# A change to a kernel

A Trainium2 kernel in raw Bass for eight cores. Each change is traced through the code before it is run; then its result is given, and at the end why.

## The inputs

The reference program's inputs, by name, type and shape, before any split over the cores:

~~~text
x: float32 [8, 256, 128]
ctx_1024: float32 [8, 256, 128]
g_xattn: float32 [2]
g_ffn: float32 [2]
L0_xattn_WK: float32 [128, 128]
L0_xattn_WV: float32 [128, 128]
L0_xattn_WQ: float32 [128, 128]
L0_ffn_w_gate: float32 [512, 128]
L0_ffn_w_up: float32 [512, 128]
L0_ffn_w_down: float32 [128, 512]
L1_xattn_Wq: float32 [128, 128]
L1_xattn_Wkv: float32 [128, 256]
L1_ffn_norm_w: float32 [128]
L1_ffn_wq: float32 [128, 2048]
L1_ffn_keys: float32 [8, 32, 2, 128]
L1_ffn_expert_down: float32 [1024, 128]
L1_ffn_expert_up: float32 [1024, 128]
~~~

## The kernel

This version passes the check below. Parts that the changes do not touch are left out, as marked.

~~~python
from contextlib import ExitStack
import numpy as np
import concourse.bass as bass
from concourse import mybir
F32 = mybir.dt.float32
BF16 = mybir.dt.bfloat16
ALU = mybir.AluOpType
ACT = mybir.ActivationFunctionType
AX = mybir.AxisListType
CORES = 8
P = 128
ROUND = 1.5 * 2.0 ** 23
NEG = -1.0e30
LN_EPS = 1e-5
RMS_EPS = 1e-5
SLACK = 2.0 ** -22
# ... lines 17 to 24 stand in the diff
                  Wq, Wkv, norm_w, wq, keys, expert_down, expert_up, out):
    SEQ, D = x.shape
    T = SEQ // P
    INNER = w_gate.shape[0]
    IC = INNER // P
    HEADS, NK = keys.shape[0], keys.shape[1]
    NE = NK * NK
    EC = NE // P
    HP = HEADS * 2
    PK = 2 * NK
    SIMW = HEADS * PK
    SCALE = 1.0 / float(np.sqrt(D))
    UNITS = T * HEADS
# ... lines 38 to 45 stand in the diff
    NC = NF + NK
    pe_units = [u for u in range(UNITS) if u not in POOL_UNITS]
    chosen = lambda u: SELECTS.index(u) + 1
# ... lines 49 to 51 left out
    with ExitStack() as stack:
        def sb(name, shape, dt=F32):
            return stack.enter_context(nc.sbuf_tensor(name, shape, dt))
        def sem(name):
            return stack.enter_context(nc.semaphore(name))
        ring = [stack.enter_context(nc.psum_tensor(f"ring{i}", [P, NE], F32)) for i in range(2)]
        summed = stack.enter_context(nc.psum_tensor("summed", [P, EC, P], F32))
        work = stack.enter_context(nc.psum_tensor("work", [P, NE], F32))
        bank = [work[:, i * 512:(i + 1) * 512] for i in range(2)]
# ... lines 61 to 68 stand in the diff
        minus_identb = sb("minus_identb", [P, P], BF16)
        ones = sb("ones", [P, P])
        centre = sb("centre", [P, P])
        causal = sb("causal", [P, P], BF16)
        pick_hm = sb("pick_hm", [P, NE], BF16)
        pick_lo = sb("pick_lo", [P, 2, NE], BF16)
# ... lines 75 to 89 left out
        norm_col = sb("norm_col", [P, 1])
# ... lines 91 to 97 left out
        downT = sb("downT", [P, NE])
        up = sb("up", [P, EC, P])
# ... lines 100 to 108 left out
        xs = sb("xs", [P, T, P])
        stats = sb("stats", [P, T, 6])
        mv = sb("mv", [P, T, 2])
        var_eps = sb("var_eps", [P, T])
        rstd = sb("rstd", [P, T])
        xhat = sb("xhat", [P, T, P])
        ctxT = sb("ctxT", [P, SEQ])
        xhatT = sb("xhatT", [P, SEQ])
        xsT = sb("xsT", [P, 2, SEQ])
        kqT = sb("kqT", [P, SEQ])
# ... lines 119 to 124 left out
        gate_rstd = sb("gate_rstd", [P, T])
        probs = sb("probs", [P, T, SEQ])
        probsT = sb("probsT", [P, T, T, P])
# ... lines 128 to 136 stand in the diff
        step = sb("step", [P, T])
        adeq_inv = sb("adeq_inv", [P, T])
        step_down = sb("step_down", [P, T])
        adeq = sb("adeq", [P, 3, T])
        hqT = sb("hqT", [P, SEQ], BF16)
        silu = sb("silu", [P, T, INNER])
        hh = sb("hh", [P, T, INNER])
        hhT = sb("hhT", [P, T, IC, P], BF16)
        xnT = sb("xnT", [P, SEQ])
        hidden = sb("hidden", [P, EC, SEQ])
# ... lines 147 to 153 stand in the diff
        second9 = sb("second9", [P, T, HEADS, 9])
        tail2 = sb("tail2", [P, T, HEADS, NK])
        top_half = sb("top_half", [P, T, HEADS])
        near2 = sb("near2", [P, T, HEADS, 2])
# ... lines 158 to 163 stand in the diff
            "x_in", "ctx_in", "wq0_in", "wk0_in", "v0_in", "kv1_in", "wq1_in", "gates_landed", "gate_in", "up_w_in",
            "down_w_in"))
        keys_landed, experts_in, norm_in, up_in, y_out = map(sem, (
            "keys_landed", "experts_in", "norm_in", "up_in", "y_out"))
        wq_landed = [sem("wq_low_landed"), sem("wq_high_landed")]
        pick_parts, norm_ready = map(sem, ("pick_parts", "norm_ready"))
        pool_const, dve_const, pick_const, gates_mm, gates_ready, w_turned, w_inT_ready, w_qk_mm = map(sem, (
            "pool_const", "dve_const", "pick_const", "gates_mm", "gates_ready", "w_turned", "w_inT_ready", "w_qk_mm"))
        w_qk_ready, abs_summed, abs_mm, w_mean_ready, w_inv_ready, w_rounded, tern_ready, tern_turned = map(sem, (
            "w_qk_ready", "abs_summed", "abs_mm", "w_mean_ready", "w_inv_ready", "w_rounded", "tern_ready",
            "tern_turned"))
        ternT_ready, c_down_ready, keys_turned, keysT_ready, wq_turned, wqT_ready, down_turned = map(sem, (
            "ternT_ready", "c_down_ready", "keys_turned", "keysT_ready", "wq_turned", "wqT_ready", "down_turned"))
        downT_ready, keys_folded, w_folded_ready, w_sim_mm, w_sim_ready = map(sem, (
            "downT_ready", "keys_folded", "w_folded_ready", "w_sim_mm", "w_sim_ready"))
        ln_stats, ln_aggr, ln_eps_added, rstd_ready, xhat_ready, ctx_turned, ctxT_ready, v_mm, v_ready = map(sem, (
            "ln_stats", "ln_aggr", "ln_eps_added", "rstd_ready", "xhat_ready", "ctx_turned", "ctxT_ready", "v_mm",
            "v_ready"))
        xhat_turned, xhatT_ready, kq_mm, kqT_ready, scores_mm, max_found, probs_ready, probs_turned = map(sem, (
            "xhat_turned", "xhatT_ready", "kq_mm", "kqT_ready", "scores_mm", "max_found", "probs_ready",
            "probs_turned"))
        probsT_ready, pv_mm, rinv_ready, rgate_ready, res_ready, centred, amax_ready, floor_sq_ready = map(sem, (
            "probsT_ready", "pv_mm", "rinv_ready", "rgate_ready", "res_ready", "centred", "amax_ready",
            "floor_sq_ready"))
        floor_ready, unit_ready, unit_inv_ready, step_ready, adeq_ready, adeq_inv_ready, floor_up_ready = map(sem, (
            "floor_ready", "unit_ready", "unit_inv_ready", "step_ready", "adeq_ready", "adeq_inv_ready",
# ... lines 190 to 200 stand in the diff
        hidden_mm, hidden_ready, top8_found, tail_ready, cand_ready, tail_added, first_done, first_removed = map(sem, (
            "hidden_mm", "hidden_ready", "top8_found", "tail_ready", "cand_ready", "tail_added", "first_done",
            "first_removed"))
        second_done, top_half_ready, slack_ready, near_ready, theta_ready, pairs_mm, pairs_read, pool_pairs, selected = map(sem, (
            "second_done", "top_half_ready", "slack_ready", "near_ready", "theta_ready", "pairs_mm", "pairs_read", "pool_pairs",
            "selected"))
        head_summed, gw_ready = map(sem, (
            "head_summed", "gw_ready"))
        out_mm, y_ready = map(sem, (
            "out_mm", "y_ready"))
# ... lines 211 to 213 left out
        def flat(t):
            return t.rearrange("p a b -> p (a b)")
        @block.sync
        def _(sp):
# ... lines 218 to 223 left out
            for i, gt in enumerate((g_xattn, g_ffn)):
                sp.dma_start(gates_in[0:1, 2 * i:2 * i + 2], gt.unsqueeze(0)).then_inc(gates_landed, 16)
            sp.dma_start(norm_row[:], norm_w.unsqueeze(0)).then_inc(norm_in, 16)
# ... lines 227 to 230 left out
            for j in range(2):
                sp.dma_start(wq_in[:, j * NE:(j + 1) * NE], wq[:, j * NE:(j + 1) * NE]).then_inc(wq_landed[j], 16)
            sp.dma_start(down_in[:], expert_down.rearrange("(c p) d -> p c d", p=P)).then_inc(experts_in, 16)
            sp.dma_start(up[:], expert_up.rearrange("(c p) d -> p c d", p=P)).then_inc(up_in, 16)
            for t in range(T):
                sp.wait_ge(y_ready, t + 1)
# ... lines 237 to 239 left out
        def _(pool):
            tt = nc.gpsimd.tensor_tensor
            nc.gpsimd.memset(ident[:], 0.0).then_inc(pool_const, 1)
            nc.gpsimd.memset(mhalf[:], -0.5).then_inc(pool_const, 1)
            nc.gpsimd.memset(identb[:], 0.0).then_inc(pool_const, 1)
# ... lines 245 to 252 stand in the diff
            nc.gpsimd.affine_select(out=causal[:], in_=causal[:], compare_op=ALU.is_ge, fill=NEG, base=0,
                                    pattern=[[-1, P]], channel_multiplier=1).then_inc(pool_const, 1)
            def rstd_of(nth):
                pool.wait_ge(ln_eps_added, nth + 1 if nth < 2 else T + 3)
                tt(rstd[:], var_eps[:], mhalf[:], ALU.pow).then_inc(rstd_ready, 1)
            def rstd_of_tile(t):
                pool.wait_ge(ln_eps_added, t + 3)
                tt(rstd[:, t:t + 1], var_eps[:, t:t + 1], mhalf[:, t:t + 1], ALU.pow).then_inc(rstd_ready, 1)
            def pick_rows():
                pool.wait_ge(pick_parts, 5)
                pool.wait_ge(xhat_ready, 1)
# ... lines 264 to 274 stand in the diff
            def candidates(t):
                s1 = sim[:, t, :].rearrange("p (h q k) -> p h q k", q=2, k=NK)[:, :, 0, :]
                tv = top8[:, t].rearrange("p (h q) r -> p h q r", q=2)
                pool.wait_ge(sim_ready, SIM_PARTS[t][-1])
                pool.wait_ge(top8_found, 2 * t + 2)
                last = tt(cand[:, t, :, 0:NK], s1, tv[:, :, 1, 0:1].broadcast_to([P, HEADS, NK]), ALU.add)
                at = NK
                for a, b, c in GRID:
                    shape = [P, HEADS, b - a, c - 1]
                    n = (b - a) * (c - 1)
                    last = tt(cand[:, t, :, at:at + n].rearrange("p h (a c) -> p h a c", c=c - 1),
                              tv[:, :, 1, 1:c].unsqueeze(2).broadcast_to(shape),
                              tv[:, :, 0, a:b].unsqueeze(3).broadcast_to(shape), ALU.add)
                    at += n
                last.then_inc(cand_ready, 1)
            def tail_candidates(t):
                tv = top8[:, t].rearrange("p (h q) r -> p h q r", q=2)
                pool.wait_ge(tail_ready, 2 * t + 2)
                tt(cand[:, t, :, NF:NC], tail2[:, t], tv[:, :, 0, 0:1].broadcast_to([P, HEADS, NK]),
                   ALU.add).then_inc(tail_added, 1)
            def pairs(u):
                t, h = divmod(u, HEADS)
                half = sim[:, t, h * PK:(h + 1) * PK].rearrange("p (q k) -> p q k", q=2)
                tt(weight[:, u, :].rearrange("p (i j) -> p i j", j=NK),
                   half[:, 0, :].unsqueeze(2).broadcast_to([P, NK, NK]),
                   half[:, 1, :].unsqueeze(1).broadcast_to([P, NK, NK]), ALU.add).then_inc(pool_pairs, 1)
            rstd_of(0)
            pick_rows()
            pool.wait_ge(floor_sq_ready, 1)
            tt(floor[:, 0, :], floor_sq[:], half[:], ALU.pow).then_inc(floor_ready, 1)
# ... lines 305 to 325 stand in the diff
            def keep_warm(times, to):
                for _ in range(times):
                    mm(to, warm_in[:], warm_in[:], start=True, stop=True, skip_group_check=True)
            spare_sum = summed[:, 7, :]
            spare_value = ring[1][:, 512:512 + P]
            spare_fold = bank[0][:, 384:512]
            def fold(layer):
                pe.wait_ge(w_inT_ready, layer + 1)
                mm(ring[1][:, layer * P:(layer + 1) * P], w_inT[:, 2 * layer, :], w_inT[:, 2 * layer + 1, :],
# ... lines 335 to 340 left out
            def turn_xhat():
                pe.wait_ge(xhat_ready, 1)
# ... lines 343 to 345 left out
            def turn_xs(layer, t):
                pe.wait_ge(res_ready, (layer + 1) * T + t + 1)
                turn(ring[0][:, t * 512:t * 512 + P], xs[:, t, :], ident[:]).then_inc(xs_turned, 1)
            def project(layer):
                pe.wait_ge(w_qk_ready, 1)
                pe.wait_ge(xhatT_ready, 1)
                mm(ring[0][:, 512:512 + SEQ], w_qk[:, 0, :], xhatT[:], start=True, stop=True).then_inc(kq_mm, 1)
            def project_tile(t):
                pe.wait_ge(w_qk_ready, 2)
                pe.wait_ge(xsT_ready, t + 1)
                mm(ring[0][:, t * 512 + P:t * 512 + 2 * P], w_qk[:, 1, :], xsT[:, 0, t * P:(t + 1) * P],
                   start=True, stop=True).then_inc(kq_mm, 1)
            def scores(q):
# ... lines 359 to 361 left out
                mm(scored[0][q][:, q * P:n], identb[:], causal[:], start=False, stop=True).then_inc(scores_mm, 1)
# ... lines 363 to 396 left out
            def gate_and_up(t):
                for i, done in ((0, gate_mm), (1, up_mm)):
                    if t == 0:
                        pe.wait_ge(ternT_ready, i + 1)
                    mm(ring[t][:, i * INNER:(i + 1) * INNER], hqT[:, t * P:(t + 1) * P], ffn_ternT[:, i, :],
                       start=True, stop=True).then_inc(done, 1)
            def turn_hidden(t):
                pe.wait_ge(hh_rounded, t + 1)
# ... lines 405 to 407 left out
                last.then_inc(hh_turned, 1)
            def contract(t):
                pe.wait_ge(silu_ready, T)
                pe.wait_ge(hhT_ready, t + 1)
                for c in range(IC):
                    last = mm(ring[1][:, t * 512:t * 512 + P], hhT[:, t, c, :],
                              ffn_ternT[:, 2, c * P:(c + 1) * P], start=(c == 0), stop=(c == IC - 1))
                last.then_inc(down_mm, 1)
            def turn_down(j):
                pe.wait_ge(experts_in, 16)
                for i in range(4):
                    last = turn(summed[:, 4 * j + i, :], down_in[:, 4 * j + i, :], ident[:])
# ... lines 420 to 426 stand in the diff
            pe.wait_ge(wq0_in, 16)
            turn(bank[0][:, P:2 * P], w_in[:, 1, :], ident[:]).then_inc(w_turned, 1)
            pe.wait_ge(ctx_in, 16)
            for t in range(T):
                last = turn(bank[1][:, t * P:(t + 1) * P], cin[:, t, :], ident[:])
            last.then_inc(ctx_turned, 1)
            keep_warm(6, spare_sum)
            fold(0)
            keep_warm(8, spare_sum)
# ... lines 436 to 447 left out
            mm(ring[0][:, 4:5], norm_row[0:1, :], ones[0:1, 0:1], start=True, stop=True).then_inc(gates_mm, 1)
            pe.wait_ge(abs_summed, 2)
            mm(ring[1][:, 0:2], ones[:], w_abs[:, 0:2], start=True, stop=True).then_inc(abs_mm, 1)
# ... lines 451 to 455 left out
            turn(ring[0][:, 512 + P:512 + 2 * P], w_kv1[:, 0:P], ident[:]).then_inc(w_turned, 1)
# ... lines 457 to 515 left out
            mm(ring[1][:, 512:512 + SIMW], centre[:], w_folded[:], start=True, stop=True).then_inc(w_sim_mm, 1)
# ... lines 517 to 521 left out
            keep_warm(10, spare_fold)
            turn_xs(1, 0)
            turn_probs(1, 1)
# ... lines 525 to 665 stand in the diff
        @block.scalar
        def _(act):
            cp = lambda o, i: nc.scalar.activation(o, i, ACT.Copy)
            def load_table(function):
                nc.scalar.activation(table_probe[:], minus_round[:], function)
# ... lines 671 to 673 left out
            load_table(ACT.Exp)
            def fold(layer):
                act.wait_ge(w_qk_mm, layer + 1)
                nc.scalar.activation(w_qk[:, layer, :], ring[1][:, layer * P:(layer + 1) * P], ACT.Copy,
                                     scale=SCALE).then_inc(w_qk_ready, 1)
            def turned_xhat():
                act.wait_ge(xhat_turned, 1)
                cp(xhatT[:], ring[0][:, 0:SEQ]).then_inc(xhatT_ready, 1)
            def turned_xs(layer, t):
                act.wait_ge(xs_turned, layer * T + t + 1)
                cp(xsT[:, layer, t * P:(t + 1) * P], ring[0][:, t * 512:t * 512 + P]).then_inc(xsT_ready, 1)
            def project(layer):
                act.wait_ge(kq_mm, 1)
                cp(kqT[:], ring[0][:, 512:512 + SEQ]).then_inc(kqT_ready, 1)
            def project_tile(t):
                act.wait_ge(kq_mm, t + 2)
                cp(kqT[:, t * P:(t + 1) * P], ring[0][:, t * 512 + P:t * 512 + 2 * P]).then_inc(kqT_ready, 1)
            def values(layer):
                act.wait_ge(v_mm, layer + 1)
                cp(flat(v[:, layer]), ring[1][:, 512 + layer * SEQ:512 + (layer + 1) * SEQ]).then_inc(v_ready, 1)
            def exponential(layer, q):
                width = len(key_tiles(layer, q)) * P
                if layer == 0:
                    act.wait_ge(max_found, q + 1)
                    nc.scalar.activation(probs[:, q, 0:width], scored[layer][q][:, 0:width], ACT.Exp,
                                         bias=nmax[:, q:q + 1], accum_out=rowsum[:, q:q + 1]).then_inc(probs_ready, 1)
                else:
                    act.wait_ge(max_scaled, q + 1)
                    nc.scalar.activation(probs[:, q, 0:width], scored[layer][q][:, 0:width], ACT.Exp,
                                         bias=nmax_scaled[:, q:q + 1], scale=rstd[:, q:q + 1],
# ... lines 704 to 708 left out
            def ternary(i, ps):
                act.wait_ge(tern_turned, i + 1)
                nc.scalar.activation(ffn_ternT[:, i, :], ps, ACT.Identity,
                                     bias=minus_round[:, 0:1]).then_inc(ternT_ready, 1)
# ... lines 713 to 715 left out
            def silu_of(t):
                act.wait_ge(gate_mm, t + 1)
                nc.scalar.activation(silu[:, t, :], ring[t][:, 0:INNER], ACT.Silu,
                                     scale=adeq[:, 0, t:t + 1]).then_inc(silu_ready, 1)
# ... lines 720 to 733 left out
            cp(norm_col[:], ring[0][:, 4:5]).then_inc(norm_ready, 1)
            act.wait_ge(w_turned, 2)
            cp(flat(w_inT[:, 2:4, :]), ring[0][:, 512:512 + SEQ]).then_inc(w_inT_ready, 1)
# ... lines 737 to 742 left out
            cp(keysT[:].rearrange("p a q d -> p (a q d)"), bank[1]).then_inc(keysT_ready, 1)
            turned_wq(0, flat(summed[:]))
            turned_wq(1, ring[1][:])
            def turned_down(j):
                act.wait_ge(down_turned, j + 1)
                cp(downT[:, j * 512:(j + 1) * 512], flat(summed[:, 4 * j:4 * j + 4, :])).then_inc(downT_ready, 1)
# ... lines 749 to 755 left out
            act.wait_ge(hh_turned, 1)
            nc.scalar.activation(flat(hhT[:, 0]), ring[0][:, 0:512], ACT.Identity,
                                 bias=minus_round[:, 0:1]).then_inc(hhT_ready, 1)
            turned_xs(0, 0)
            project_tile(0)
            act.wait_ge(keys_folded, EC)
            nc.scalar.activation(w_folded[:], bank[0], ACT.Copy, scale=norm_col[:, 0:1]).then_inc(w_folded_ready, 1)
            turned_xs(0, 1)
            exponential(1, 0)
            project_tile(1)
            turned_probs(1, 0)
# ... lines 767 to 776 stand in the diff
                        act.wait_ge(sim_mm, j + 1)
                        cp(sim[:, 0, j * SIMW // 2:(j + 1) * SIMW // 2], first_sim[:, j]).then_inc(sim_ready, 1)
# ... lines 779 to 849 stand in the diff
            tsc = nc.vector.tensor_scalar
            stt = nc.vector.scalar_tensor_tensor
            nc.vector.memset(ones[:], 1.0).then_inc(dve_const, 1)
# ... lines 853 to 859 stand in the diff
            nc.vector.tensor_reduce(pick_half[:], ident[:].rearrange("p (a q k) -> p q a k", a=2, q=2), AX.XY,
                                    ALU.add).then_inc(pick_parts, 1)
            nc.vector.tensor_reduce(pick_low[:], ident[:].rearrange("p (a k) -> p a k", a=2), AX.X,
# ... lines 863 to 867 left out
            def statistics(nth):
                dve.wait_ge(ln_stats, (nth + 1) * T)
                carry(nth)
                for t in range(T):
                    nc.vector.bn_aggr(mv[:, t, :], stats[:, t, :]).then_inc(ln_aggr, 1)
                dve.wait_ge(ln_aggr, (nth + 1) * T)
                if nth == 3:
                    tsc(var_eps[:], mv[:, :, 1], 1.0 + RMS_EPS, LN_EPS * RMS_EPS, ALU.mult,
                        ALU.add).then_inc(ln_eps_added, 1)
                else:
                    if nth == 1:
                        tsc(floor_sq[:], mv[:, :, 1], MIN_STEP ** 2, MIN_STEP ** 2 * LN_EPS, ALU.mult,
                            ALU.add).then_inc(floor_sq_ready, 1)
                    tsc(var_eps[:], mv[:, :, 1], LN_EPS, None, ALU.add).then_inc(ln_eps_added, 1)
            def normalise(nth, src):
                dve.wait_ge(rstd_ready, nth + 1)
                for t in range(T):
                    i = tsc(xhat[:, t, :], src[:, t, :], mv[:, t, 0:1], rstd[:, t:t + 1], ALU.subtract, ALU.mult)
                i.then_inc(xhat_ready, 1)
            def statistics_of_tile(t):
                dve.wait_ge(ln_stats, 2 * T + t + 1)
                nc.vector.bn_aggr(mv[:, t, :], stats[:, t, :]).then_inc(ln_aggr, 1)
                dve.wait_ge(ln_aggr, 2 * T + t + 1)
                tsc(var_eps[:, t:t + 1], mv[:, t, 1:2], LN_EPS, None, ALU.add).then_inc(ln_eps_added, 1)
# ... lines 892 to 1112 left out
            def threshold(t):
                dve.wait_ge(near_ready, t + 1)
                nc.vector.tensor_reduce(theta[:, t, :], near2[:, t], AX.X, ALU.max).then_inc(theta_ready, 1)
            def select(u):
# ... lines 1117 to 1151 stand in the diff
            first_round(0, 0)
            first_round(0, 1)
            without_first(0, 0)
            without_first(0, 1)
            second_round(0, 0)
# ... lines 1157 to 1163 stand in the diff
            first_round(1, 0)
            first_round(1, 1)
            without_first(1, 0)
# ... lines 1167 to 1180 stand in the diff
            finish(1)
_TOKENS = ['x', 'ctx_1024']
_WEIGHTS = ['g_xattn', 'g_ffn', 'L0_xattn_WK', 'L0_xattn_WV', 'L0_xattn_WQ', 'L0_ffn_w_gate',
# ... lines 1184 to 1203 left out
~~~

## The check

Each version is built for the chip and then run in the instruction-level simulator with its race detector on. The run must end, and the outputs must be finite and agree with the reference within bounds. A version can fail by a data race, a semaphore race, a deadlock, NaN or inf, wrong values, a read of memory that it has not written, or a refusal by the build. The simulator fills memory that was never written with NaN and refuses most reads of bytes that still belong to an earlier tile.

## Change 1, to the kernel above

~~~diff
--- before.py
+++ after.py
@@ -17,8 +17,10 @@
 QMAX = 127.0
 MIN_MAX = 1e-5
 MIN_STEP = MIN_MAX / QMAX
-POOL_UNITS = (0, 1, 8, 9, 10, 11)
-SELECTS = (2, 3, 4, 5, 6, 7, 0, 1) + tuple(range(8, 16))
+POOL_UNITS = (0, 1, 2, 3, 8, 9)
+MASKED = (2, 3, 8, 9)
+SELECTS = (0, 1, 4, 5, 6, 7, 10, 11, 12, 13, 14, 15)
+SUM_ORDER = ((0, 1, 4, 5, 6, 7, 2, 3), (10, 11, 8, 12, 13, 9, 14, 15))
 WARM_START = 22
 WARM_WEIGHTS = 6
 def flamingo_core(nc, x, ctx_1024, g_xattn, g_ffn, WK, WV, WQ, w_gate, w_up, w_down,
@@ -38,8 +40,9 @@
     HALF = HEADS // 2
     heads = lambda j: range(j * HALF, (j + 1) * HALF)
     SIM_PARTS = ((1, 2), (3, 3))
-    SPLIT_PARTS = ((0, 1), (1,))
-    SLOTS = HALF + HALF // 2
+    SPLIT_FROM = (4, 2)
+    SPLIT = [HEADS - n for n in SPLIT_FROM]
+    SLOTS = max(SPLIT) + max(SPLIT) // 2
     LN_COUNT = 4
     GRID = [(0, 1, 8), (1, 2, 8), (2, 4, 5), (4, 8, 3)]
     NF = NK + sum((b - a) * (c - 1) for a, b, c in GRID)
@@ -61,8 +64,12 @@
         scored = [bank, [bank[1], ring[1][:, 0:512]]]
         first_sim = work.rearrange("p (b c) -> p b c", b=2)[:, :, 0:SIMW // 2]
         second_sim = ring[1][:, 0:SIMW]
-        second_half = ring[1][:, SIMW // 2:SIMW]
-        slots = [ring[0][:], work[:], ring[1][:]]
+        flat_summed = summed.rearrange("p c t -> p (c t)")
+        rest = [bank[1][:, 0:SIMW // 2], ring[1][:, SPLIT_FROM[1] * PK:SIMW]]
+        turned_xn = ring[1][:, 512:512 + SEQ]
+        slots = {4: work[:], 5: ring[1][:], 6: ring[0][:], 7: work[:], 10: ring[1][:], 11: ring[0][:],
+                 12: flat_summed, 13: ring[1][:], 14: ring[0][:], 15: flat_summed}
+        projected = [work[:, 0:P], ring[0][:, 0:P]]
         sums = [summed, work.rearrange("p (c t) -> p c t", t=P)]
         ident = sb("ident", [P, P])
         identb = sb("identb", [P, P], BF16)
@@ -128,9 +135,6 @@
         amax = sb("amax", [P, T])
         floor_sq = sb("floor_sq", [P, T])
         half = sb("half", [P, T])
-        minus_one = sb("minus_one", [P, T])
-        minus_rstd = sb("minus_rstd", [P, T])
-        offset = sb("offset", [P, T])
         floor = sb("floor", [P, 2, T])
         unit = sb("unit", [P, 2, T])
         unit_inv = sb("unit_inv", [P, 2, T])
@@ -147,7 +151,7 @@
         sim = sb("sim", [P, T, SIMW])
         sim_hm = sb("sim_hm", [P, T, HEADS, 2, PK], BF16)
         sim_lo = sb("sim_lo", [P, T, HEADS, PK], BF16)
-        splitT = sb("splitT", [P, T, 2, SLOTS, P], BF16)
+        splitT = sb("splitT", [P, T, SLOTS, P], BF16)
         top8 = sb("top8", [P, T, HP, 8])
         cand = sb("cand", [P, T, HEADS, NC])
         first8 = sb("first8", [P, T, HEADS, 8])
@@ -158,6 +162,8 @@
         theta = sb("theta", [P, T, HEADS])
         warm_in = sb("warm_in", [P, P], BF16)
         weight = sb("weight", [P, UNITS, NE])
+        mask = sb("mask", [P, 2, NE])
+        minus_theta = sb("minus_theta", [P, HEADS])
         gw = sb("gw", [P, T, EC, P])
         y = sb("y", [P, T, P])
         x_in, ctx_in, wq0_in, wk0_in, v0_in, kv1_in, wq1_in, gates_landed, gate_in, up_w_in, down_w_in = map(sem, (
@@ -190,11 +196,13 @@
             "floor_up_ready"))
         step_down_ready, hq_rounded, hq_turned, hqT_ready, gate_mm, up_mm, silu_ready, hh_ready = map(sem, (
             "step_down_ready", "hq_rounded", "hq_turned", "hqT_ready", "gate_mm", "up_mm", "silu_ready", "hh_ready"))
-        hh_rounded, hh_turned, hhT_ready, down_mm, xs_turned, xsT_ready, max_scaled, minus_rstd_ready = map(sem, (
+        hh_rounded, hh_turned, hhT_ready, down_mm, xs_turned, xsT_ready, max_scaled, xn_centred = map(sem, (
             "hh_rounded", "hh_turned", "hhT_ready", "down_mm", "xs_turned", "xsT_ready", "max_scaled",
-            "minus_rstd_ready"))
-        offset_ready, gate_rstd_ready, xn_turned, xnT_ready = map(sem, (
-            "offset_ready", "gate_rstd_ready", "xn_turned", "xnT_ready"))
+            "xn_centred"))
+        gate_rstd_ready, xn_turned, xnT_ready = map(sem, (
+            "gate_rstd_ready", "xn_turned", "xnT_ready"))
+        minus_theta_ready, mask_above, mask_ready, pool_selected = map(sem, (
+            "minus_theta_ready", "mask_above", "mask_ready", "pool_selected"))
         sim_mm, sim_hi_ready, sim_ready, rest_mm, mid_ready, low_mm, lo_ready, split_turned, splitT_ready = map(sem, (
             "sim_mm", "sim_hi_ready", "sim_ready", "rest_mm", "mid_ready", "low_mm", "lo_ready", "split_turned",
             "splitT_ready"))
@@ -245,8 +253,7 @@
             nc.gpsimd.memset(causal[:], 0.0).then_inc(pool_const, 1)
             nc.gpsimd.memset(minus_identb[:], 0.0).then_inc(pool_const, 1)
             nc.gpsimd.memset(half[:], 0.5).then_inc(pool_const, 1)
-            nc.gpsimd.memset(minus_one[:], -1.0).then_inc(pool_const, 1)
-            pool.wait_ge(pool_const, 7)
+            pool.wait_ge(pool_const, 6)
             for t, value in ((ident, 1.0), (identb, 1.0), (minus_identb, -1.0)):
                 nc.gpsimd.affine_select(out=t[:], in_=t[:], compare_op=ALU.not_equal, fill=value, base=0,
                                         pattern=[[-1, P]], channel_multiplier=1).then_inc(pool_const, 1)
@@ -264,11 +271,11 @@
                 tt(pick_hm[:].rearrange("p (i j) -> p i j", j=NK),
                    pick_one[:, 0, :].unsqueeze(2).broadcast_to([P, NK, NK]),
                    pick_one[:, 1, :].unsqueeze(1).broadcast_to([P, NK, NK]), ALU.add).then_inc(pick_const, 1)
-            def norm_offset():
+            def normalise():
                 pool.wait_ge(rstd_ready, T + 3)
-                tt(minus_rstd[:], rstd[:], minus_one[:], ALU.mult).then_inc(minus_rstd_ready, 1)
-                pool.wait_ge(minus_rstd_ready, 1)
-                tt(offset[:], mv[:, :, 0], minus_rstd[:], ALU.mult).then_inc(offset_ready, 1)
+                tt(xhat[:], xs[:], mv[:, :, 0:1].broadcast_to([P, T, P]), ALU.subtract).then_inc(xn_centred, 1)
+                pool.wait_ge(xn_centred, 1)
+                tt(xhat[:], xhat[:], rstd[:].unsqueeze(2).broadcast_to([P, T, P]), ALU.mult).then_inc(xhat_ready, 1)
             def gate_scale():
                 pool.wait_ge(gates_ready, 1)
                 tt(gate_rstd[:], rstd[:], gates[:, 3:4].broadcast_to([P, T]), ALU.mult).then_inc(gate_rstd_ready, 1)
@@ -305,21 +312,27 @@
             rstd_of(1)
             for t in range(T):
                 rstd_of_tile(t)
+            def masked(u):
+                n = MASKED.index(u)
+                pool.wait_ge(mask_ready, n + 1)
+                tt(weight[:, u, :], weight[:, u, :], mask[:, n % 2, :], ALU.mult).then_inc(pool_selected, 1)
             candidates(0)
+            rstd_of(3)
+            normalise()
             tail_candidates(0)
-            rstd_of(3)
-            norm_offset()
-            gate_scale()
             pairs(0)
             pairs(1)
-            pool.wait_ge(sim_ready, SIM_PARTS[1][0])
+            candidates(1)
+            gate_scale()
+            pairs(2)
+            pairs(3)
+            masked(2)
+            tail_candidates(1)
+            masked(3)
             pairs(8)
             pairs(9)
-            candidates(1)
-            pairs(10)
-            pool.wait_ge(selected, HEADS)
-            pairs(11)
-            tail_candidates(1)
+            masked(8)
+            masked(9)
         @block.tensor
         def _(pe):
             mm, turn = nc.tensor.matmul, nc.tensor.transpose
@@ -420,7 +433,7 @@
                 last.then_inc(down_turned, 1)
             pe.wait_ge(dve_const, 3)
             keep_warm(WARM_START, spare_sum)
-            pe.wait_ge(pool_const, 11)
+            pe.wait_ge(pool_const, 10)
             pe.wait_ge(wk0_in, 16)
             turn(bank[0][:, 0:P], w_in[:, 0, :], ident[:])
             keep_warm(4, spare_sum)
@@ -525,141 +538,129 @@
             pe.wait_ge(w_sim_ready, 1)
             keep_warm(5, spare_fold)
             pe.wait_ge(xsT_ready, T + 1)
+            def less(t, part, ready, done):
+                pe.wait_ge(ready, t + 1)
+                mm(rest[t], minus_identb[:], part[:, SPLIT_FROM[t]:HEADS, :], start=False, stop=True,
+                   skip_group_check=True).then_inc(done, 1)
+            def turn_split(t):
+                pe.wait_ge(lo_ready, t + 1)
+                sT = flat_summed.bitcast(BF16)
+                for i in range(SPLIT[t]):
+                    turn(sT[:, i * P:(i + 1) * P],
+                         sim_hm[:, t, SPLIT_FROM[t] + i, :, :].rearrange("p a s -> p (a s)"), identb[:])
+                for i in range(SPLIT[t] // 2):
+                    h, slot = SPLIT_FROM[t] + 2 * i, SPLIT[t] + i
+                    last = turn(sT[:, slot * P:(slot + 1) * P],
+                                sim_lo[:, t, h:h + 2, :].rearrange("p a s -> p (a s)"), identb[:])
+                last.then_inc(split_turned, 1)
+            def pairs(u):
+                t, h = divmod(u, HEADS)
+                i = h - SPLIT_FROM[t]
+                s = slots[u]
+                pe.wait_ge(splitT_ready, t + 1)
+                for k in range(NE // 512):
+                    mm(s[:, k * 512:(k + 1) * 512], splitT[:, t, i, :], pick_hm[:, k * 512:(k + 1) * 512],
+                       start=True, stop=False)
+                for k in range(NE // 512):
+                    last = mm(s[:, k * 512:(k + 1) * 512], splitT[:, t, SPLIT[t] + i // 2, :],
+                              pick_lo[:, h % 2, k * 512:(k + 1) * 512], start=False, stop=True)
+                last.then_inc(pairs_mm, 1)
+            def sum_head(u):
+                t = u // HEADS
+                at = SUM_ORDER[t].index(u)
+                if u in MASKED:
+                    pe.wait_ge(pool_selected, MASKED.index(u) + 1)
+                else:
+                    pe.wait_ge(selected, chosen(u))
+                for c in range(EC):
+                    last = mm(sums[t][:, c, :], weight[:, u, c * P:(c + 1) * P], ident[:],
+                              start=(at == 0 and c % 4 == 0), stop=(at == HEADS - 1 and c % 4 == 3),
+                              is_transpose=True, skip_group_check=True)
+                    if u == UNITS - 1 and c == EC // 2 - 1:
+                        last.then_inc(head_summed, 1)
+                        pe.wait_ge(selected, len(SELECTS) + 1)
+                last.then_inc(head_summed, 1)
+            def project_out(t):
+                for c in range(EC):
+                    if c % 2 == 0:
+                        pe.wait_ge(gw_ready, 1 if t == 0 else 2 + c // 2)
+                    last = mm(projected[t], gw[:, t, c, :], up[:, c, :], start=(c == 0), stop=(c == EC - 1))
+                last.then_inc(out_mm, 1)
+            def turn_xn():
+                pe.wait_ge(xhat_ready, 2)
+                for t in range(T):
+                    last = turn(turned_xn[:, t * P:(t + 1) * P], xhat[:, t, :], ident[:])
+                last.then_inc(xn_turned, 1)
+            def hidden_units(n):
+                if n == 0:
+                    pe.wait_ge(xnT_ready, 1)
+                elif n >= 2:
+                    pe.wait_ge(hidden_ready, n - 1)
+                for k in range(2):
+                    c = 2 * n + k
+                    at = n % 2 * 512 + k * SEQ
+                    last = mm(ring[0][:, at:at + SEQ], downT[:, c * P:(c + 1) * P], xnT[:], start=True, stop=True)
+                last.then_inc(hidden_mm, 1)
             for j in range(2):
                 mm(first_sim[:, j], xsT[:, 1, 0:P], w_sim[:, j * SIMW // 2:(j + 1) * SIMW // 2], start=True,
                    stop=True).then_inc(sim_mm, 1)
             attend(1, 1)
-            keep_warm(13, spare_value)
+            less(0, sim_hm[:, 0, :, 0, :], sim_hi_ready, rest_mm)
+            keep_warm(10, spare_value)
             turn_xs(1, 1)
-            keep_warm(7, spare_value)
+            less(0, sim_hm[:, 0, :, 1, :], mid_ready, low_mm)
+            keep_warm(5, spare_value)
             pe.wait_ge(xsT_ready, T + 2)
             mm(second_sim, xsT[:, 1, P:2 * P], w_sim[:], start=True, stop=True).then_inc(sim_mm, 1)
-            def less(t, part, ready, done):
-                pe.wait_ge(ready, t + 1)
-                if t == 0:
-                    for j in range(2):
-                        last = mm(first_sim[:, j], minus_identb[:], part[:, j * HALF:(j + 1) * HALF, :], start=False,
-                                  stop=True,
-                                  skip_group_check=True)
-                else:
-                    last = mm(second_half, minus_identb[:], part[:, HALF:HEADS, :], start=False, stop=True,
-                              skip_group_check=True)
-                last.then_inc(done, 1)
-            def turn_split(t, to):
-                pe.wait_ge(lo_ready, t + 1)
-                sT = to.bitcast(BF16)
-                for j in SPLIT_PARTS[t]:
-                    slot = lambda i: sT[:, j * NE + i * P:j * NE + (i + 1) * P]
-                    for i in range(HALF):
-                        turn(slot(i), sim_hm[:, t, j * HALF + i, :, :].rearrange("p a s -> p (a s)"), identb[:])
-                    for i in range(HALF // 2):
-                        h = j * HALF + 2 * i
-                        last = turn(slot(HALF + i), sim_lo[:, t, h:h + 2, :].rearrange("p a s -> p (a s)"), identb[:])
-                    last.then_inc(split_turned, 1)
-            def pairs(u):
-                t, h = divmod(u, HEADS)
-                n = pe_units.index(u)
-                j, i = divmod(h, HALF)
-                if t == 0:
-                    s = slots[n % 3]
-                    pe.wait_ge(splitT_ready, j + 1)
-                    if n == 2:
-                        pe.wait_ge(lo_ready, T)
-                    if n >= 3:
-                        pe.wait_ge(selected, chosen(pe_units[n - 3]))
-                else:
-                    s = ring[n % 2][:]
-                    pe.wait_ge(splitT_ready, 3)
-                    if u < 14:
-                        pe.wait_ge(selected, chosen((5, 7)[n % 2]))
-                    else:
-                        pe.wait_ge(pairs_read, n - 1)
-                for k in range(NE // 512):
-                    mm(s[:, k * 512:(k + 1) * 512], splitT[:, t, j, i, :], pick_hm[:, k * 512:(k + 1) * 512],
-                       start=True, stop=False)
-                for k in range(NE // 512):
-                    last = mm(s[:, k * 512:(k + 1) * 512], splitT[:, t, j, HALF + i // 2, :],
-                              pick_lo[:, h % 2, k * 512:(k + 1) * 512], start=False, stop=True)
-                last.then_inc(pairs_mm, 1)
-            def sum_head(u):
-                t, h = divmod(u, HEADS)
-                pe.wait_ge(selected, chosen(u))
-                if u == HEADS:
-                    pe.wait_ge(hidden_ready, EC // 4)
-                first, final = chosen(u) % HEADS == 1, chosen(u) % HEADS == 0
-                for c in range(EC):
-                    last = mm(sums[t][:, c, :], weight[:, u, c * P:(c + 1) * P], ident[:],
-                              start=(first and c % 4 == 0), stop=(final and c % 4 == 3),
-                              is_transpose=True, skip_group_check=True)
-                    if u == UNITS - 1 and c == EC // 2 - 1:
-                        last.then_inc(head_summed, 1)
-                        pe.wait_ge(selected, UNITS + 1)
-                last.then_inc(head_summed, 1)
-            def project_out(t):
-                pe.wait_ge(pairs_read, len(pe_units))
-                for c in range(EC):
-                    if c % 2 == 0:
-                        pe.wait_ge(gw_ready, 1 if t == 0 else 2 + c // 2)
-                    last = mm(ring[t][:, 0:P], gw[:, t, c, :], up[:, c, :], start=(c == 0), stop=(c == EC - 1))
-                last.then_inc(out_mm, 1)
-            def turn_xn():
-                pe.wait_ge(xhat_ready, 2)
-                pe.wait_ge(selected, chosen(6))
-                for t in range(T):
-                    last = turn(work[:, t * P:(t + 1) * P], xhat[:, t, :], ident[:])
-                last.then_inc(xn_turned, 1)
-            def hidden_units(n):
-                if n == 0:
-                    pe.wait_ge(xnT_ready, 1)
-                else:
-                    pe.wait_ge(hidden_ready, n)
-                for k in range(4):
-                    c = 4 * n + k
-                    last = mm(work[:, k * SEQ:(k + 1) * SEQ], downT[:, c * P:(c + 1) * P], xnT[:], start=True,
-                              stop=True)
-                last.then_inc(hidden_mm, 1)
-            less(0, sim_hm[:, 0, :, 0, :], sim_hi_ready, rest_mm)
-            keep_warm(13, spare_value)
-            less(0, sim_hm[:, 0, :, 1, :], mid_ready, low_mm)
-            less(1, sim_hm[:, 1, :, 0, :], sim_hi_ready, rest_mm)
-            keep_warm(9, spare_value)
-            turn_split(0, flat(summed[:]))
-            less(1, sim_hm[:, 1, :, 1, :], mid_ready, low_mm)
+            turn_split(0)
+            keep_warm(12, spare_value)
             pe.wait_ge(pick_const, 3)
             pe.wait_ge(up_in, 16)
-            keep_warm(10, ring[0][:, 0:P])
-            pairs(2)
-            pairs(3)
-            pe.wait_ge(splitT_ready, 2)
-            turn_split(1, flat(summed[:]))
             pairs(4)
-            pe.wait_ge(splitT_ready, 3)
-            keep_warm(24, spare_sum)
+            less(1, sim_hm[:, 1, :, 0, :], sim_hi_ready, rest_mm)
+            turn_xn()
+            less(1, sim_hm[:, 1, :, 1, :], mid_ready, low_mm)
+            keep_warm(8, ring[0][:, 0:P])
+            hidden_units(0)
+            turn_split(1)
+            hidden_units(1)
+            pe.wait_ge(lo_ready, T)
             pairs(5)
-            sum_head(2)
+            hidden_units(2)
+            hidden_units(3)
+            pe.wait_ge(splitT_ready, T)
+            keep_warm(10, spare_sum)
+            pe.wait_ge(hidden_ready, EC // 2)
             pairs(6)
-            sum_head(3)
+            sum_head(0)
+            sum_head(1)
+            pe.wait_ge(selected, chosen(4))
             pairs(7)
             sum_head(4)
+            pe.wait_ge(selected, chosen(5))
+            pairs(10)
             sum_head(5)
-            turn_xn()
+            pe.wait_ge(selected, chosen(6))
+            pairs(11)
             sum_head(6)
-            hidden_units(0)
+            sum_head(7)
+            sum_head(2)
+            sum_head(3)
+            project_out(0)
             pairs(12)
-            sum_head(7)
-            hidden_units(1)
+            pe.wait_ge(selected, chosen(10))
             pairs(13)
-            sum_head(0)
+            pe.wait_ge(y_ready, 1)
+            sum_head(10)
+            pe.wait_ge(selected, chosen(11))
             pairs(14)
-            sum_head(1)
+            sum_head(11)
+            sum_head(8)
+            pe.wait_ge(selected, chosen(12))
             pairs(15)
-            sum_head(8)
-            sum_head(9)
-            project_out(0)
-            sum_head(10)
-            sum_head(11)
             sum_head(12)
             sum_head(13)
+            sum_head(9)
             sum_head(14)
             sum_head(15)
             project_out(1)
@@ -767,10 +768,6 @@
             exponential(1, 1)
             turned_xs(1, 0)
             turned_probs(1, 1)
-            def in_psum(t):
-                if t == 0:
-                    return first_sim.rearrange("p b (h s) -> p b h s", s=PK)
-                return second_sim.rearrange("p (h s) -> p h s", s=PK)
             def scores_of(t):
                 if t == 0:
                     for j in range(2):
@@ -779,71 +776,77 @@
                 else:
                     act.wait_ge(sim_mm, 3)
                     cp(sim[:, 1, :], second_sim).then_inc(sim_ready, 1)
-            def part_of(t, scores):
-                if t == 0:
-                    return scores.rearrange("p (b h) s -> p b h s", b=2)
-                return scores[:, HALF:HEADS, :]
             def rest_of(t):
-                return in_psum(t) if t == 0 else second_half.rearrange("p (h s) -> p h s", s=PK)
+                return rest[t].rearrange("p (h s) -> p h s", s=PK)
             def high_of(t):
-                cp(part_of(t, sim_hm[:, t, :, 0, :]), rest_of(t)).then_inc(sim_hi_ready, 1)
+                cp(sim_hm[:, t, SPLIT_FROM[t]:HEADS, 0, :], rest_of(t)).then_inc(sim_hi_ready, 1)
             def mid_of(t):
                 act.wait_ge(rest_mm, t + 1)
-                cp(part_of(t, sim_hm[:, t, :, 1, :]), rest_of(t)).then_inc(mid_ready, 1)
+                cp(sim_hm[:, t, SPLIT_FROM[t]:HEADS, 1, :], rest_of(t)).then_inc(mid_ready, 1)
             def low_of(t):
                 act.wait_ge(low_mm, t + 1)
-                cp(part_of(t, sim_lo[:, t]), rest_of(t)).then_inc(lo_ready, 1)
+                cp(sim_lo[:, t, SPLIT_FROM[t]:HEADS, :], rest_of(t)).then_inc(lo_ready, 1)
             def slack_of(t):
                 act.wait_ge(top_half_ready, t + 1)
                 nc.scalar.activation(second9[:, t, :, 8], top_half[:, t], ACT.Copy,
                                      scale=-SLACK).then_inc(slack_ready, 1)
             def hidden_units(n):
                 act.wait_ge(hidden_mm, n + 1)
-                nc.scalar.activation(hidden[:, 4 * n:4 * n + 4, :].rearrange("p c t -> p (c t)"), work[:],
-                                     ACT.Gelu).then_inc(hidden_ready, 1)
-            def read_split(t, ps):
-                for j in SPLIT_PARTS[t]:
-                    act.wait_ge(split_turned, 2 * t + (j if t == 0 else 0) + 1)
-                    cp(flat(splitT[:, t, j]),
-                       ps.bitcast(BF16)[:, j * NE:j * NE + SLOTS * P]).then_inc(splitT_ready, 1)
+                nc.scalar.activation(hidden[:, 2 * n:2 * n + 2, :].rearrange("p c t -> p (c t)"),
+                                     ring[0][:, n % 2 * 512:(n % 2 + 1) * 512], ACT.Gelu).then_inc(hidden_ready, 1)
+            def read_split(t):
+                act.wait_ge(split_turned, t + 1)
+                n = SPLIT[t] + SPLIT[t] // 2
+                cp(flat(splitT[:, t, 0:n]), flat_summed.bitcast(BF16)[:, 0:n * P]).then_inc(splitT_ready, 1)
             def read_pairs(u):
-                n = pe_units.index(u)
-                act.wait_ge(pairs_mm, n + 1)
-                cp(weight[:, u, :], slots[n % 3] if u < HEADS else ring[n % 2][:]).then_inc(pairs_read, 1)
-            def normalise():
-                act.wait_ge(offset_ready, 1)
-                for t in range(T):
-                    last = nc.scalar.activation(xhat[:, t, :], xs[:, t, :], ACT.Identity, bias=offset[:, t:t + 1],
-                                                scale=rstd[:, t:t + 1])
-                last.then_inc(xhat_ready, 1)
+                act.wait_ge(pairs_mm, pe_units.index(u) + 1)
+                cp(weight[:, u, :], slots[u]).then_inc(pairs_read, 1)
             def normalised():
                 act.wait_ge(xn_turned, 1)
-                nc.scalar.activation(xnT[:], work[:, 0:SEQ], ACT.Copy, scale=norm_col[:, 0:1]).then_inc(xnT_ready, 1)
+                nc.scalar.activation(xnT[:], turned_xn, ACT.Copy, scale=norm_col[:, 0:1]).then_inc(xnT_ready, 1)
+            def below():
+                act.wait_ge(theta_ready, 1)
+                nc.scalar.activation(minus_theta[:], theta[:, 0, :], ACT.Copy, scale=-1.0).then_inc(minus_theta_ready, 1)
+            def above_of(u):
+                n = MASKED.index(u)
+                act.wait_ge(pool_pairs, POOL_UNITS.index(u) + 1)
+                act.wait_ge(minus_theta_ready, 1)
+                nc.scalar.activation(mask[:, n % 2, :], weight[:, u, :], ACT.Relu,
+                                     bias=minus_theta[:, u:u + 1]).then_inc(mask_above, 1)
+            def sign_of(u):
+                n = MASKED.index(u)
+                act.wait_ge(mask_above, n + 1)
+                nc.scalar.activation(mask[:, n % 2, :], mask[:, n % 2, :], ACT.Sign).then_inc(mask_ready, 1)
             scores_of(0)
             high_of(0)
+            mid_of(0)
             turned_xs(1, 1)
-            mid_of(0)
+            low_of(0)
+            load_table(ACT.Gelu)
             scores_of(1)
+            read_split(0)
             high_of(1)
-            low_of(0)
+            slack_of(0)
+            read_pairs(4)
             mid_of(1)
-            read_split(0, flat(summed[:]))
+            normalised()
             low_of(1)
-            slack_of(0)
-            read_pairs(2)
-            read_split(1, flat(summed[:]))
-            read_pairs(3)
+            hidden_units(0)
+            read_split(1)
+            hidden_units(1)
+            read_pairs(5)
+            hidden_units(2)
+            hidden_units(3)
             slack_of(1)
-            read_pairs(4)
-            normalise()
-            load_table(ACT.Gelu)
-            for u in range(5, 8):
-                read_pairs(u)
-            normalised()
-            hidden_units(0)
-            read_pairs(12)
-            hidden_units(1)
-            for u in range(13, 16):
+            read_pairs(6)
+            below()
+            above_of(2)
+            read_pairs(7)
+            sign_of(2)
+            above_of(3)
+            read_pairs(10)
+            sign_of(3)
+            for u in range(11, 16):
                 read_pairs(u)
         @block.vector
         def _(dve):
@@ -853,7 +856,7 @@
             nc.vector.memset(minus_round[:], -ROUND).then_inc(dve_const, 1)
             nc.vector.memset(warm_in[:], 1.0).then_inc(dve_const, 1)
             nc.vector.memset(near2[:], 1e-37)
-            dve.wait_ge(pool_const, 11)
+            dve.wait_ge(pool_const, 10)
             tsc(centre[:], ident[:], 1.0 / P, None, ALU.subtract).then_inc(dve_const, 1)
             nc.vector.tensor_reduce(pick_col[:], ident[:].rearrange("p (b k) -> p k b", k=NK), AX.X,
                                     ALU.add).then_inc(pick_parts, 1)
@@ -1117,35 +1120,41 @@
                 t, h = divmod(u, HEADS)
                 w = weight[:, u, :]
                 if u in pe_units:
-                    n = pe_units.index(u)
-                    dve.wait_ge(pairs_read, n + 1)
+                    dve.wait_ge(pairs_read, pe_units.index(u) + 1)
                 else:
                     dve.wait_ge(pool_pairs, POOL_UNITS.index(u) + 1)
                 dve.wait_ge(theta_ready, t + 1)
-                source = slots[n % 3] if u in pe_units and t == 0 else w
+                source = slots[u] if u in pe_units else w
                 for part in [slice(0, NE)] if u < UNITS - 1 else [slice(0, NE // 2), slice(NE // 2, NE)]:
                     stt(w[:, part], source[:, part], theta[:, t, h:h + 1], w[:, part], ALU.is_ge,
                         ALU.mult).then_inc(selected, 1)
+            def mask_of(u):
+                t, h = divmod(u, HEADS)
+                dve.wait_ge(pool_pairs, POOL_UNITS.index(u) + 1)
+                dve.wait_ge(theta_ready, t + 1)
+                dve.wait_ge(pool_selected, MASKED.index(u) - 1)
+                tsc(mask[:, MASKED.index(u) % 2, :], weight[:, u, :], theta[:, t, h:h + 1], None,
+                    ALU.is_ge).then_inc(mask_ready, 1)
             def weigh(t, j):
                 parts = 1 if t == 0 else 4
                 part = slice(j * EC // parts, (j + 1) * EC // parts)
-                dve.wait_ge(hidden_ready, EC // 4)
+                dve.wait_ge(hidden_ready, EC // 2)
                 dve.wait_ge(head_summed, HEADS if t == 0 else UNITS + j // 2)
                 nc.vector.tensor_tensor(gw[:, t, part], sums[t][:, part], hidden[:, part, t * P:(t + 1) * P],
                                         ALU.mult).then_inc(gw_ready, 1)
             def finish(t):
                 dve.wait_ge(gate_rstd_ready, 1)
                 dve.wait_ge(out_mm, t + 1)
-                stt(y[:, t, :], ring[t][:, 0:P], gate_rstd[:, t:t + 1], xs[:, t, :], ALU.mult,
+                stt(y[:, t, :], projected[t], gate_rstd[:, t:t + 1], xs[:, t, :], ALU.mult,
                     ALU.add).then_inc(y_ready, 1)
             best_halves(0, 0)
             residual(1, 1, xs)
             residual_sum(2, 1)
             best_halves(0, 1)
             best_half(0)
+            statistics(3)
             tails(0, 0)
             tails(0, 1)
-            statistics(3)
             best_halves(1, 0)
             best_halves(1, 1)
             best_half(1)
@@ -1157,7 +1166,7 @@
             second_round(0, 1)
             near(0)
             threshold(0)
-            for u in SELECTS[0:8]:
+            for u in SELECTS[0:6]:
                 select(u)
             tails(1, 0)
             tails(1, 1)
@@ -1167,14 +1176,14 @@
             without_first(1, 1)
             second_round(1, 0)
             second_round(1, 1)
+            weigh(0, 0)
             near(1)
             threshold(1)
-            select(8)
-            weigh(0, 0)
-            for u in range(9, 13):
-                select(u)
+            mask_of(8)
+            mask_of(9)
+            select(10)
             finish(0)
-            for u in range(13, 16):
+            for u in range(11, 16):
                 select(u)
             for j in range(4):
                 weigh(1, j)
~~~

### Trace

1. Hunks in order.
- Constants: POOL_UNITS, MASKED, SELECTS, SUM_ORDER.
- SPLIT_FROM, SPLIT, SLOTS.
- PSUM views `flat_summed`, `rest`, `turned_xn`, `slots`, `projected`.
- SBUF: `minus_one`, `minus_rstd`, `offset` removed, `splitT` reshaped, `mask` and `minus_theta` added.
- Semaphores: `xn_centred`, `minus_theta_ready`, `mask_above`, `mask_ready`, `pool_selected`.
- Pool: one memset fewer, `normalise` moved here, `masked` added, calls reordered.
- PE: `pool_const` wait 10, helpers rewritten, schedule reordered.
- ACT: split of fewer heads, two-chunk hidden, `below`, `above_of`, `sign_of`, new order.
- DVE: `mask_of`, `weigh`, `finish`, `statistics(3)` earlier, selects reordered.

2. Sizes. Four PSUM tensors [P,NE] fp32 with 512-column banks give NE=1024, NK=32, EC=8; HEADS=8, T=2, PK=64, SIMW=512. SPLIT=[4,6], SLOTS=9. `rest[0]` is bank[1] columns 0:256, heads 4 to 7, matching `first_sim[:, 1]`. `rest[1]` is ring[1] columns 128:512, heads 2 to 7. `splitT` falls from 6144 to 4608 bytes and `mask` adds 8192; the full sum cannot be formed from the printed lines.

3. Constants count. Memsets: ident, mhalf, identb, causal, minus_identb, half, so 6. Affine selects add 4, total 10. The printed waits on PE and DVE both ask for 10. This agrees.

4. Split. Tile 0 fills slots 0 to 5; tile 1 fills 0 to 8, slot 8 starting at bf16 element 1024, exactly the second bank of `summed`. No slot straddles a bank. Unit 4 has i=0, low slot 4, `pick_lo[:, 0]`; unit 15 has i=5, low slot 6+2=8, `pick_lo[:, 1]`. The low part is turned from heads 6 and 7 there, so it is right. Does a transpose clear bits needed by `less`? The Trainium skill's PSUM page gives the bank as the zero region; `less` accumulates in bank[1] and ring[1]'s first bank, while turns go to `summed` and `turned_xn` to ring[1]'s second bank. No shared bank.

5. Early PE and ACT orders. PE: less hi 0, turn_xs(1,1), less mid 0, second_sim, turn_split(0), pairs(4), less hi 1, turn_xn, less mid 1, hidden 0, turn_split(1), hidden 1, pairs(5), hidden 2, hidden 3. ACT: high 0, mid 0, turned_xs, low 0, scores 1, read_split(0), high 1, slack 0, read_pairs(4), mid 1, normalised, low 1, hidden 0, read_split(1), hidden 1, read_pairs(5), hidden 2, hidden 3. Each ACT wait names a PE step whose own waits name earlier ACT steps. `turn_xn` also needs `xhat_ready` 2 from Pool, which needs `candidates(0)` and DVE `statistics(3)`; neither printed chain leads back to PE's later work. `carry` is left out.

6. PSUM reuse early. pairs(4) writes `work` after splitT_ready 1, behind ACT's low_of(0). hidden 0 writes ring[0] columns 0:512; hidden 1 writes 512:1024 without a wait, but the last reader, turned_xs(1,1), is covered by `xsT_ready, T + 2`. hidden 2 waits `hidden_ready` 1 and hidden 3 waits 2, the right halves. pairs(5) takes ring[1] after lo_ready 2, and xnT_ready was met in hidden 0. pairs(6) takes ring[0] after hidden_ready 4. Closed.

7. PSUM reuse later. chosen: 0→1, 1→2, 4→3, 5→4, 6→5, 7→6, 10→7, 11→8, 12→9, 15→12. pairs(7) takes `work` after 3; pairs(10) ring[1] after 4; pairs(11) ring[0] after 5. pairs(12) takes `summed` after project_out(0), which waited gw_ready 1, DVE's read of the sums. pairs(13) waits 7, pairs(14) 8, pairs(15) 9. project_out(0) writes `work` after sum_head(7) waited 6, so select(7) has read it. sum_head(10) restarts `work` after y_ready 1. project_out(1) writes ring[0] after unit 14 is selected. Closed.

8. Sums. PE calls 0,1,4,5,6,7,2,3 then 10,11,8,12,13,9,14,15, exactly SUM_ORDER, so start and stop fall on the first and last. head_summed is 8 after tile 0, 16 at unit 15's half, 17 at the end; `weigh` asks 8, 16, 17. The final select gives selected 13 = len(SELECTS)+1.

9. Can `mask_ready` be met by the wrong increment? ACT raises it for units 2 and 3, DVE for 8 and 9. mask_of(8) waits pool_pairs 5. Pool's fifth `pairs` is pairs(8), issued after masked(3), which waited mask_ready 2. DVE's first increment therefore follows both ACT increments and that wait. masked(8) needs 3 and masked(9) needs 4, both from in-order DVE.

10. Mask buffers. mask[0] holds unit 2, then 8; mask_of(8) waits pool_selected 1. mask[1] holds 3, then 9; mask_of(9) waits 2. sign_of waits mask_above n+1 before its in-place read. Pool's in-place weight write follows ACT's read through mask_ready. `minus_theta[:, u:u+1]` is used for u=2,3, both tile 0, after `below`.

11. Does Relu then Sign equal is_ge? It differs only when a score equals theta. `slack_of` supplies `-SLACK` times top_half beside the second-round values, and theta is the maximum of near2, whose fill is 1e-37. The arithmetic of `near` is left out; the slack of 2^-22 points to theta strictly below the last chosen score. Nothing printed shows equality.

12. Deadlock around masks. ACT above_of(2) needs pool_pairs 3 and theta 1; pairs(2) follows candidates(1), needing top8_found 4, which DVE produces before threshold(0). sign_of(3) stands after read_pairs(10), needing PE pairs(10), needing selected 4. DVE has issued selects 0 to 7 by then, each on pairs_read up to 4. tail_candidates(1) sits behind masked(2), and DVE supplies tails(1) after the selects. weigh(0,0) needs heads 2 and 3, needing pool_selected 2, none of it behind DVE's later work. finish(0) waits out_mm 1; PE reaches it before waiting y_ready. No cycle.

13. Pool `normalise` writes xhat, waits xn_centred before reading it back, and reads rstd after rstd_ready 5. GpSimd operands are all SBUF. `select` takes one PSUM tensor and one SBUF tensor, legal by the Trainium skill's PSUM page.

14. Weighing: no fault was found. The riskiest new access is the shared `mask_ready` and mask buffer at mask_of(8); `dve.wait_ge(pool_pairs, POOL_UNITS.index(u) + 1)` with the pool_selected wait closes it. The remaining doubt is space, equality at theta and left-out helpers. The forecast is a pass.

Verdict before the run: it passes the check (chance of passing: 80 in 100).

### Result

The version passed the check. It also gave the right result on a Trainium2 chip.

## Why change 1 passed

A near version failed with a data race:

~~~text
PsumBankConflict: PSUM bank conflict (core 0): Activation READ(ring0) and the earlier PE WRITE(ring0) both use PSUM bank 1, partitions 0-31, and nothing orders them: the earlier instruction is PE instruction #314 and engine Activation is only synchronized with PE instructions through #304.
Prior Instruction I-553 :  PE Matmult out=[dt.float32@ring0_set+512:[[1024, 128], [1, 128]]] in=[dt.bfloat16@warm_in_set:[[128, 128], [1, 128]], dt.bfloat16@warm_in_set:[[128, 128], [1, 128]]] start_tensor_calc=True stop_tensor_calc=True tile_size=(128, 128) tile_position=(0, 0) 
[cut]
~~~

From that version to this one:

~~~diff
--- before.py
+++ after.py
@@ -629,8 +629,8 @@
             hidden_units(2)
             hidden_units(3)
-            keep_warm(10, ring[0][:, 512:512 + P])
+            pe.wait_ge(splitT_ready, T)
+            keep_warm(10, spare_sum)
             pe.wait_ge(hidden_ready, EC // 2)
             pairs(6)
-            pe.wait_ge(splitT_ready, T)
             sum_head(0)
             sum_head(1)
~~~

It holds at the seam after `hidden_units(3)` on PE. ACT's `hidden_units(3)` reads `ring[0]` columns 512:1024, because `n % 2` is 1, so that bank stays busy until `hidden_ready` reaches 4.

The near version ran `keep_warm(10, ring[0][:, 512:512 + P])` there, before `pe.wait_ge(hidden_ready, EC // 2)`. The message names a PE write at `ring0_set+512` reading `warm_in`, PE instruction #314. ACT is ordered with PE only through #304, and the gap is exactly the ten warm matmuls. The line for the ACT read is cut off, but it can be placed: `hidden_units(3)` reads this bank, and its wait for `hidden_mm` 4 orders ACT behind the last hidden matmul, the one just before the ten warm ones, which is #304. The deciding rule comes from the message and the Trainium skill's PSUM page: two engines may not use one bank and quadrant unordered.

This version warms `spare_sum`, which is `summed[:, 7, :]` in the second bank of `summed`. That bank has its own reader. `read_split(1)` copies 9 × 128 = 1152 bf16 values, 576 fp32 columns, so it enters the same bank. `pe.wait_ge(splitT_ready, T)`, now ahead of the warm matmuls, closes that. No run shown here has the new target with the wait left late. `pairs(6)` still waits for `hidden_ready` 4 before it writes `ring[0]`.

The trace in hindsight. The outcome was foreseen, and steps 6 to 10 closed most of the reuse. Step 6 tested `pairs(6)` against `hidden_ready` 4 but passed over the `keep_warm(10, spare_sum)` just before it, so the seam where the near version failed was never tested. Step 14 named the mask buffers as riskiest instead.

Step 12 is false in "DVE has issued selects 0 to 7": `SELECTS[0:6]` is units 0, 1, 4, 5, 6, 7, without 2 and 3, and `selected` 4 needs only 0, 1, 4 and 5. Its finding of no cycle stands. Step 5 says too much in "Each ACT wait names a PE step": `slack_of(0)` waits for `top_half_ready`, which no printed PE step raises.

Recounted and right: 10 `pool_const`, 13 `selected`, 17 `head_summed`. Step 11 rested on left-out lines of `near`. The pass settles space and shows that, for the check's inputs, equality at theta moved no output out of bounds.

To carry over. When filler matmuls on PE are moved or retargeted, treat them as real PSUM writes: find the last reader of the whole bank they hit, and check that PE's wait for that reader stands before them, not only before the next useful matmul.
